# Layer-norm statistics of the edge-sorting phase moved from VectorE to ScalarE accumulations

A Trainium2 kernel in raw Bass, reviewed for correctness before it was run.

## The reference

~~~python
import numpy as np
import jax
import jax.numpy as jnp
def _softmax(x, axis=-1):
    return jax.nn.softmax(x, axis=axis)
def _gelu(x):
    return jax.nn.gelu(x, approximate=True)
def _silu(x):
    return jax.nn.silu(x)
def _sigmoid(x):
    return jax.nn.sigmoid(x)
def _layernorm(x, axis=-1, eps=1e-05):
    m = jnp.mean(x, axis=axis, keepdims=True)
    v = jnp.var(x, axis=axis, keepdims=True)
    return (x - m) / jnp.sqrt(v + eps)
def _scatter_add(tgt, idx, src, axis=0):
    return tgt.at[idx].add(src)
def _segment_sum(src, seg, n):
    return jax.ops.segment_sum(src, seg, n)
kernel_name = 'mk_gnn_ffn_d1_gnn_r8_95a2b8'
def setup_inputs(seed: int=0):
    np.random.seed(seed)
    _w = jnp.asarray
    def _rec_inputs():
        import jax
        import jax.numpy as jnp
        _gk = jax.random.key(seed)
        x = -0.0002117 + 1 * jax.random.normal(jax.random.fold_in(_gk, 1), (12500, 256), jnp.float32)
        src = jax.random.randint(jax.random.fold_in(_gk, 2), (200000,), 0, 12500, jnp.int32)
        dst = jax.random.randint(jax.random.fold_in(_gk, 3), (200000,), 0, 12500, jnp.int32)
        _o = jnp.argsort(dst, stable=True)
        src = src[_o]
        dst = dst[_o]
        edge_weight = jax.random.uniform(jax.random.fold_in(_gk, 12), (200000,), jnp.float32, 0.0, 1)
        return (x, src, dst, edge_weight)
    x, src, dst, edge_weight = _rec_inputs()
    def _L0_gnn_setup():
        import jax, jax.numpy as jnp
        import numpy as np
        N = 12500
        E = 400000
        DI = 256
        DO = 256
        BN_EPS = 1e-05
        def _bn_relu(h, gamma, beta):
            mean = jnp.mean(h, axis=0)
            var = jnp.var(h, axis=0)
            hn = (h - mean) * jax.lax.rsqrt(var + BN_EPS)
            return jax.nn.relu(hn * gamma + beta)
        key = jax.random.key(seed)
        ks = jax.random.split(key, 6)
        x = jax.random.normal(ks[0], (N, DI), dtype=jnp.float32)
        edge_row = jax.random.randint(ks[1], (E,), 0, N, dtype=jnp.int32)
        edge_col = jax.random.randint(ks[2], (E,), 0, N, dtype=jnp.int32)
        edge_vals = jnp.ones((E,), dtype=jnp.float32)
        eps = jnp.zeros((1,), dtype=jnp.float32)
        W1 = jax.random.normal(ks[3], (DI, DO), dtype=jnp.float32) * 0.05
        b1 = jnp.zeros((DO,), dtype=jnp.float32)
        g1 = jnp.ones((DO,), dtype=jnp.float32)
        be1 = jnp.zeros((DO,), dtype=jnp.float32)
        W2 = jax.random.normal(ks[4], (DO, DO), dtype=jnp.float32) * 0.05
        b2 = jnp.zeros((DO,), dtype=jnp.float32)
        g2 = jnp.ones((DO,), dtype=jnp.float32)
        be2 = jnp.zeros((DO,), dtype=jnp.float32)
        return {'x': x, 'edge_row': edge_row, 'edge_col': edge_col, 'edge_vals': edge_vals, 'eps': eps, 'W1': W1, 'b1': b1, 'g1': g1, 'be1': be1, 'W2': W2, 'b2': b2, 'g2': g2, 'be2': be2}
    _L0_gnn_all = _L0_gnn_setup()
    _L0_gnn_in = {k: v for k, v in _L0_gnn_all.items() if k in ('eps', 'W1', 'b1', 'g1', 'be1', 'W2', 'b2', 'g2', 'be2')}
    del _L0_gnn_all
    def _L0_ffn_setup():
        import jax, jax.numpy as jnp
        import numpy as np
        C = 256
        HID = 1024
        E = 8
        TEMP = 1.0
        key = jax.random.key(seed)
        ks = jax.random.split(key, 7)
        x = jax.random.normal(ks[0], (8, 2048, C), dtype=jnp.float32)
        W1 = jax.random.normal(ks[1], (C, HID), dtype=jnp.float32) * 0.02
        b1 = jnp.zeros((HID,), dtype=jnp.float32)
        Wg = jax.random.normal(ks[2], (HID, E), dtype=jnp.float32) * 0.02
        bg = jnp.zeros((E,), dtype=jnp.float32)
        Wd = jax.random.normal(ks[3], (E, HID, C), dtype=jnp.float32) * 0.02
        bd = jnp.zeros((E, C), dtype=jnp.float32)
        return {'x': x, 'W1': W1, 'b1': b1, 'Wg': Wg, 'bg': bg, 'Wd': Wd, 'bd': bd}
    _L0_ffn_all = _L0_ffn_setup()
    _L0_ffn_in = {k: v for k, v in _L0_ffn_all.items() if k in ('W1', 'b1', 'Wg', 'bg', 'Wd', 'bd')}
    del _L0_ffn_all
    return {'x': x, 'src': src, 'dst': dst, 'edge_weight': edge_weight, 'L0_gnn_eps': _L0_gnn_in['eps'], 'L0_gnn_W1': _L0_gnn_in['W1'], 'L0_gnn_b1': _L0_gnn_in['b1'], 'L0_gnn_g1': _L0_gnn_in['g1'], 'L0_gnn_be1': _L0_gnn_in['be1'], 'L0_gnn_W2': _L0_gnn_in['W2'], 'L0_gnn_b2': _L0_gnn_in['b2'], 'L0_gnn_g2': _L0_gnn_in['g2'], 'L0_gnn_be2': _L0_gnn_in['be2'], 'L0_ffn_W1': _L0_ffn_in['W1'], 'L0_ffn_b1': _L0_ffn_in['b1'], 'L0_ffn_Wg': _L0_ffn_in['Wg'], 'L0_ffn_bg': _L0_ffn_in['bg'], 'L0_ffn_Wd': _L0_ffn_in['Wd'], 'L0_ffn_bd': _L0_ffn_in['bd']}
def reference(x, src, dst, edge_weight, L0_gnn_eps, L0_gnn_W1, L0_gnn_b1, L0_gnn_g1, L0_gnn_be1, L0_gnn_W2, L0_gnn_b2, L0_gnn_g2, L0_gnn_be2, L0_ffn_W1, L0_ffn_b1, L0_ffn_Wg, L0_ffn_bg, L0_ffn_Wd, L0_ffn_bd):
    import jax
    import jax.numpy as jnp
    def _L0_gnn_ref(x, edge_row, edge_col, edge_vals, eps, W1, b1, g1, be1, W2, b2, g2, be2):
        import jax, jax.numpy as jnp
        import numpy as np
        N = 12500
        E = 400000
        DI = 256
        DO = 256
        BN_EPS = 1e-05
        def _bn_relu(h, gamma, beta):
            mean = jnp.mean(h, axis=0)
            var = jnp.var(h, axis=0)
            hn = (h - mean) * jax.lax.rsqrt(var + BN_EPS)
            return jax.nn.relu(hn * gamma + beta)
        n = x.shape[0]
        msgs = edge_vals[:, None] * x[edge_col]
        agg = jax.ops.segment_sum(msgs, edge_row, num_segments=n)
        h = (1.0 + eps[0]) * x + agg
        h = _bn_relu(h @ W1 + b1, g1, be1)
        h = _bn_relu(h @ W2 + b2, g2, be2)
        return h
    def _L0_ffn_ref(x, W1, b1, Wg, bg, Wd, bd):
        import jax, jax.numpy as jnp
        import numpy as np
        C = 256
        HID = 1024
        E = 8
        TEMP = 1.0
        orig_shape = x.shape
        xf = x.reshape(-1, orig_shape[-1])
        H = jax.nn.gelu(xf @ W1 + b1, approximate=False)
        probs = jax.nn.softmax((H @ Wg + bg) / TEMP, axis=-1)
        assign = jnp.argmax(probs, axis=-1)
        out = jnp.zeros_like(xf)
        for e in range(Wd.shape[0]):
            y = H @ Wd[e] + bd[e]
            sel = (assign == e)[:, None]
            out = out + jnp.where(sel, probs[:, e:e + 1] * y, 0.0)
        return out.reshape(orig_shape)
    x = x + _L0_gnn_ref(_layernorm(x, axis=-1), src, dst, edge_weight, L0_gnn_eps, L0_gnn_W1, L0_gnn_b1, L0_gnn_g1, L0_gnn_be1, L0_gnn_W2, L0_gnn_b2, L0_gnn_g2, L0_gnn_be2)
    x = x + _L0_ffn_ref(_layernorm(x, axis=-1)[None], L0_ffn_W1, L0_ffn_b1, L0_ffn_Wg, L0_ffn_bg, L0_ffn_Wd, L0_ffn_bd)[0]
    return x
_drawn_inputs = setup_inputs
def setup_inputs(seed=0):
    import zlib
    import numpy as np
    out = dict(_drawn_inputs(seed))
    spreads = {'L0_gnn_b1': (0.0, 0.8),
     'L0_gnn_g1': (1.0, 0.2),
     'L0_gnn_be1': (0.0, 0.1),
     'L0_gnn_b2': (0.0, 0.8),
     'L0_gnn_g2': (1.0, 0.2),
     'L0_gnn_be2': (0.0, 0.1),
     'L0_ffn_b1': (0.0, 0.706),
     'L0_ffn_bg': (0.0, 0.489),
     'L0_ffn_bd': (0.0, 0.692)}
    factors = {'L0_ffn_W1': 3.259, 'L0_ffn_Wg': 3.452, 'L0_ffn_Wd': 3.99}
    for name, (base, spread) in spreads.items():
        noise = np.random.default_rng([zlib.crc32(name.encode()), seed]).standard_normal(out[name].shape)
        drawn = base * np.exp(spread * noise) if base else spread * noise
        out[name] = jnp.asarray(drawn.astype(out[name].dtype))
    for name, factor in factors.items():
        out[name] = (out[name] * factor).astype(out[name].dtype)
    return out
~~~

## The kernel before

This version passed the check below.

Parts that the change does not touch are left out, as marked.

~~~python
from contextlib import ExitStack
import concourse.bass as bass
from concourse import mybir
F32 = mybir.dt.float32
F32R = mybir.dt.float32r
F16 = mybir.dt.float16
BF16 = mybir.dt.bfloat16
I32 = mybir.dt.int32
ALU = mybir.AluOpType
ACT = mybir.ActivationFunctionType
AX = mybir.AxisListType
P = 128
N = 12500
E = 200000
D = 256
DH = D // P
HID = 1024
KC = HID // P
NE = 8
EPS = 1e-5
CH = 4
CN = CH * P
NCH = -(-N // CN)
NPAD = NCH * CN
LAST = NCH - 1
GT = 14
T2 = GT // 2
GE = GT * P
NG = -(-E // GE)
GLAST = E - (NG - 1) * GE
NBK = -(-N // P)
NB = NBK + 1
RUN = 4
QS = 4
RUNS = QS * P
QJ = QS * RUN
VALS = 5
SORTED = VALS * QJ
BATCH = 28
NBATCH = NG // BATCH
PITCH = 256
ROW = D + 4
ROW_ID = D
ROW_W = D + 1
PIECE = RUN * ROW
MAXRUNS = NG * RUNS
CAPR = 608
CROWS = CAPR * RUN
CJ = CROWS // P
CA = 10
NO_SOURCE = 127 * P
FAR = float(1 << 20)
SCALE = 2048.0
CAP = -(-(N + 2 * (P - 1)) // 8) * 8
PAIRS_E = NE // 2
NOWHERE = PAIRS_E * CAP
STRAY = NOWHERE + P
REGION_ROWS = STRAY + CN
PAY_X = HID
PAY_GATE = HID + D
PAY_TOKEN = PAY_GATE + NE
PAY = PAY_TOKEN + 4
NO_TOKEN = 1 << 20
TTILES = N // P + NE
RESIDUAL_AT = 0
TURN_LOGITS_AT = 1
CHOOSE_AT = 1
MOMENTS_AT = 2
COUNT_AT = 3
PLACE_AT = 3
NORMALISE_AT = 4
XN_AT = 5
# ... lines 73 to 85 left out
ROOT_GUESS = float(0x5F3759DF)
def inverse_root(dve, steps, v, root, work, variance):
    steps.link(dve.tensor_scalar(v, variance, EPS, None, ALU.add))
    steps.link(dve.tensor_scalar(root.bitcast(I32), v.bitcast(I32), 1, None, ALU.arith_shift_right))
    steps.link(dve.tensor_scalar(root.bitcast(I32), root.bitcast(I32), -1.0, ROOT_GUESS, ALU.mult, ALU.add))
# ... lines 91 to 94 left out
class Memory:
    def __init__(self, nc, ctx, phase):
        self.nc, self.ctx, self.phase = nc, ctx, phase
    def sb(self, name, shape, dt=F32):
        return self.ctx.enter_context(self.nc.sbuf_tensor(f"{self.phase}_{name}", shape, dt))
    def ps(self, name, shape, dt=F32):
        return self.ctx.enter_context(self.nc.psum_tensor(f"{self.phase}_{name}", shape, dt))
    def sem(self, name):
        return self.ctx.enter_context(self.nc.semaphore(f"{self.phase}_{name}"))
def later(i, by):
    return not isinstance(i, int) or i >= by
class Constants:
    def __init__(self, m):
# ... lines 108 to 131 left out
        self.below = m.sb("below", [P, P])
        self.change = m.sb("change", [P, P])
        self.rank = m.sb("rank", [P, P], BF16)
        self.only = m.sb("only", [P, BATCH - 1 + P], BF16)
        self.spread = m.sb("spread", [P, BATCH, P], F16)
        self.far = m.sb("far", [P, 1])
        self.bucket = m.sb("bucket", [P, NG, GT], BF16)
        self.vals = m.sb("vals", [P, NG, T2, VALS, 2], BF16)
        self.row = m.sb("row", [P, NG, GT], BF16)
        self.slot = m.sb("slot", [P, NG * T2, VALS, 2], BF16)
        self.dest = m.sb("dest", [P, NG, QS], I32)
        self.run_node = m.sb("run_node", [P, NG, QS])
        self.first = m.sb("first", [NB, NG])
        self.bases = m.sb("bases", [1, NG], I32)
    def bucket_pairs(self, i):
        return self.bucket[:, ds(i, 1), :].rearrange("p o (a u) -> p (o a) u", u=2)
def sort_edges(nc, c, k, x, src, dst, weight, gnn_eps, plain):
    with ExitStack() as ctx:
        m = Memory(nc, ctx, "sort")
        xt = m.sb("xt", [P, 2, CH, D])
        xn = m.sb("xn", [P, 2, CH, D])
        stats = m.sb("stats", [P, CH, 6])
        mv = m.sb("mv", [P, 2, CH, 2])
        var = m.sb("var", [P, CH, 1])
        std = m.sb("std", [P, 2, CH, 1])
        rstd = m.sb("rstd", [P, 2, CH, 1])
        lift = m.sb("lift", [P, 2, CH, 1])
        eps_in = m.sb("eps_in", [P, 1])
        hot = m.sb("hot", [P, BATCH, T2, NB, 2], BF16)
        least = m.sb("least", [NG, 1])
        most = m.sb("most", [NG, 1])
        strange = m.sb("strange", [NG, 1])
        ramp = m.sb("ramp", [P, P], I32)
        line = m.sb("line", [P, P], I32)
        down = m.sb("down", [P, 1], I32)
        rev = m.sb("rev", [P, NE], I32)
        of_bucket = m.sb("of_bucket", [P, NB, 2], I32)
        of_row = m.sb("of_row", [P, P, 2], I32)
        of_run = m.sb("of_run", [P, RUNS], I32)
        run = m.sb("run", [P, QS], I32)
        only = m.sb("only", [P, BATCH - 1 + P], I32)
        equal = m.sb("equal", [P, P])
        tiles = m.sb("tiles", [BATCH, T2, NB, 2])
        pairs = m.sb("pairs", [BATCH, T2, NB])
        upto = m.sb("upto", [BATCH, T2 + 1, NB])
# ... lines 177 to 194 left out
        reached = m.sb("reached", [NB, 2, RUNS], BF16)
        dest = m.sb("dest", [P, NG, QS])
        raised = m.sb("raised", [P, 1])
        banks = m.ps("banks", [P, 2, 8, PITCH])
        ranks, counts = banks[:, 0], banks[:, 1]
        turned = banks.rearrange("p s (b h) f -> p s b (h f)", h=2)
        wide = counts.rearrange("p b f -> p (b f)").rearrange("p (g c) -> p g c", c=16)
        quarters = wide[:, 0:NG, :].rearrange("p g (q v) -> p g q v", v=4)
        raw = hot[:].rearrange("p g a b u -> p (g a b u)")
        nsrc, ndst, nw, nbits, nf = (raw[0:NG, 2 * GE * n:2 * GE * (n + 1)].bitcast(dt)
                                     for n, dt in enumerate((I32, I32, F32, I32, F32)))
        flat = raw[0:NG, 10 * GE:16 * GE].rearrange("p (a e) -> p a e", a=1 + VALS)
        spread = raw[:, 16 * GE:16 * GE + 2 * BATCH * P].bitcast(I32).rearrange("p (a m) -> p a m", a=BATCH)
        x_in = [m.sem(f"x_in{s}") for s in range(2)]
        edge_in = m.sem("edge_in")
        bases_in = m.sem("bases_in")
        eps_sem = m.sem("eps_in")
        pads_set = m.sem("pads_set")
        slot_set = m.sem("slot_set")
        iotas = m.sem("iotas")
        consts = m.sem("consts")
        var_ready = m.sem("var_ready")
        std_ready = m.sem("std_ready")
        norm_ready = m.sem("norm_ready")
        xn_ready = m.sem("xn_ready")
        stored = [m.sem(f"stored{s}") for s in range(2)]
        flat_ready = m.sem("flat_ready")
        col_done = m.sem("col_done")
        col_kept = m.sem("col_kept")
        hot_ready = m.sem("hot_ready")
        counted = m.sem("counted")
        need_ready = m.sem("need_ready")
        need_turned = m.sem("need_turned")
        runs_ready = m.sem("runs_ready")
        first_done = m.sem("first_done")
        offset_ready = m.sem("offset_ready")
        ranked = m.sem("ranked")
        reduced = m.sem("reduced")
        asked = m.sem("asked")
        answered = m.sem("answered")
        reached_ready = m.sem("reached_ready")
        placed = m.sem("placed")
        steps_sem = c.steps
# ... lines 238 to 240 left out
        COLS = 1 + VALS
        MOST = 96
        HALVES = ((0, 4), (4, T2))
        def chunk(t, i):
            return t[ds(i * CN, CN), :].rearrange("(j p) f -> p j f", p=P)
        with nc.Block() as block:
            @block.sync
            def _(sp):
# ... lines 249 to 257 left out
                def load(i, s):
                    sp.dma_start(xt[:, s, :, :], chunk(x, i)).then_inc(x_in[s], 16)
                def store(i, s):
                    sp.wait_ge(xn_ready, i + 1)
                    sp.dma_start(chunk(plain, i), xn[:, s]).then_inc(stored[s], 16)
                load(0, 0)
# ... lines 264 to 270 left out
                with sp.Fori(1, LAST // 2, 1) as i:
                    for s in range(2):
                        sp.wait_ge(xn_ready, 2 * i + s - 1)
                        load(2 * i + s, s)
                        store(2 * i + s - 2, s)
                sp.wait_ge(slot_set, 1)
                full = (N - LAST * CN) // P
                part = (N - LAST * CN) % P
                sp.dma_start(xt[:, 0, 0:full, :],
                             x[LAST * CN:LAST * CN + full * P, :].rearrange("(j p) f -> p j f", p=P)).then_inc(x_in[0], 16)
                sp.dma_start(xt[0:part, 0, full, :], x[N - part:N, :]).then_inc(x_in[0], 16)
                for i in range(LAST - 2, NCH):
                    store(i, i % 2)
# ... lines 284 to 294 left out
                pool.iota(of_run[:], [[1, RUNS]], base=0, channel_multiplier=0).then_inc(iotas, 1)
                pool.iota(run[:], [[P, QS]], base=0, channel_multiplier=1).then_inc(iotas, 1)
                pool.iota(only[:], [[1, BATCH - 1 + P]], base=1 - BATCH, channel_multiplier=0).then_inc(iotas, 1)
                pool.wait_ge(iotas, 9)
                pool.memset(nsrc[MOST:NG, :], NO_SOURCE).then_inc(pads_set, 1)
                pool.memset(nw[MOST:NG, :], 0.0).then_inc(pads_set, 1)
                pool.wait_ge(pads_set, 2)
                pool.iota(spread, [[1, BATCH], [0, P]], base=0, channel_multiplier=-1).then_inc(iotas, 1)
            @block.scalar
            def _(act):
                def keep_column(a):
                    act.wait_ge(col_done, a + 1)
                    for b in range(4):
                        tiles = min(4, GT - 4 * b)
                        from_ps = turned[:, a % 2, b, 0:tiles * NG].rearrange("p (a u g) -> p g a u", u=2, g=NG)
                        if a == 0:
                            to = k.bucket[:, :, 4 * b:4 * b + tiles].rearrange("p g (a u) -> p g a u", u=2)
                        else:
                            to = k.vals[:, :, 2 * b:2 * b + tiles // 2, a - 1, :]
                        ins = act.activation(to, from_ps, ACT.Copy)
                    ins.then_inc(col_kept, 1)
                def turn(i, s, before):
                    act.wait_ge(var_ready, i + 1)
                    act.activation(std[:, s], var[:], ACT.Sqrt).then_inc(std_ready, 1)
                    act.wait_ge(norm_ready, i + 1)
                    if later(i, 2):
                        act.wait_ge(stored[s], 16 * before)
                        act.sem_inc(act_turn, 1)
                    for j in range(CH):
                        ins = act.activation(xn[:, s, j, :], xt[:, s, j, :], ACT.Identity,
                                             scale=rstd[:, s, j, 0:1], bias=lift[:, s, j, 0:1])
                    ins.then_inc(xn_ready, 1)
                for a in range(COLS):
                    keep_column(a)
                turn(0, 0, 0)
                turn(1, 1, 0)
                with act.Fori(1, LAST // 2, 1) as i:
                    turn(2 * i, 0, i)
                    turn(2 * i + 1, 1, i)
                turn(LAST, 0, LAST // 2)
                def reach(i, s):
                    if later(i, 2):
                        act.wait_ge(placed, i - 1)
                    act.activation(reached[:, s, :], k.of_run[0:NB, :], ACT.Sign, bias=edge[:, i:i + 1]).then_inc(reached_ready, 1)
                act.wait_ge(asked, 6)
                for n in range(NG):
                    reach(n, n % 2)
            @block.vector
            def _(dve):
                steps = Steps(dve, steps_sem)
                dve.wait_ge(iotas, 9)
                dve.tensor_scalar(c.ident[:], ramp[:], 0.0, None, ALU.is_equal)
                dve.tensor_scalar(k.ident16[:], ramp[:], 0.0, None, ALU.is_equal).then_inc(consts, 1)
                dve.tensor_scalar(c.after[:], ramp[:], 0.0, None, ALU.is_gt)
                dve.tensor_scalar(k.below[:], ramp[:], 0.0, None, ALU.is_gt)
                dve.tensor_copy(c.line[:], line[:])
                dve.tensor_copy(k.down[:], down[:])
                dve.tensor_copy(c.rev[:], rev[:])
                dve.memset(c.ones16[:], 1.0)
                dve.memset(k.ones[:], 1.0)
                dve.memset(upto[:, 0, :], 0.0)
                steps.link(dve.memset(offset[:], 0.0))
                dve.tensor_copy(k.of_bucket[:], of_bucket[:])
                dve.tensor_copy(k.of_row[:], of_row[:])
                dve.tensor_copy(k.of_slot[:], of_row[:, 0:QJ, :])
                dve.tensor_copy(k.of_run[:], of_run[:])
                dve.tensor_copy(k.run[:], run[:])
                steps.link(dve.tensor_scalar(k.far[:], down[:], float(NBK), FAR, ALU.is_equal, ALU.mult))
                dve.tensor_scalar(k.only[:], only[:], 0.0, None, ALU.is_equal)
                steps.link(dve.tensor_scalar(equal[:], ramp[:], 1.0, None, ALU.is_equal))
                steps.link(dve.tensor_tensor(k.change[:], c.ident[:], equal[:], ALU.subtract))
                steps.link(dve.tensor_scalar(k.change[:], k.change[:], 0.5, None, ALU.mult))
                dve.scalar_tensor_tensor(k.change[:, 0:1], k.far[:], 0.5 / FAR, k.change[:, 0:1], ALU.mult, ALU.add)
                steps.link(dve.tensor_scalar(equal[:], c.ident[:], SCALE, None, ALU.mult))
                steps.link(dve.tensor_tensor(k.rank[:], equal[:], k.below[:], ALU.add))
                dve.wait_ge(edge_in, 16 * 10)
                steps.restart()
                steps.link(dve.tensor_scalar(nbits, nsrc, 7, None, ALU.arith_shift_right))
                dve.tensor_copy(flat[:, 0], nbits).then_inc(flat_ready, 1)
                steps.link(dve.tensor_scalar(nsrc, nsrc, P - 1, None, ALU.bitwise_and))
                steps.link(dve.tensor_copy(nf, ndst))
                dve.tensor_copy(flat[:, 2], nsrc)
                steps.link(dve.tensor_copy(least[:], nf[:, 0:1]))
                steps.link(dve.tensor_scalar(nf, nf, least[:, 0:1], None, ALU.subtract))
                dve.tensor_copy(flat[:, 1], nf).then_inc(flat_ready, 2)
                steps.link(dve.tensor_copy(flat[:, 3], nw))
                dve.sem_inc(flat_ready, 1)
                dve.tensor_reduce(most[:], nf, AX.X, ALU.max)
                steps.link(dve.tensor_reduce(least[:], nf, AX.X, ALU.min))
                steps.link(dve.tensor_tensor(nw, nw, flat[:, 3], ALU.subtract))
                steps.link(dve.tensor_copy(flat[:, 4], nw))
                dve.sem_inc(flat_ready, 1)
                steps.link(dve.tensor_tensor(nw, nw, flat[:, 4], ALU.subtract))
                steps.link(dve.tensor_copy(flat[:, 5], nw))
                dve.sem_inc(flat_ready, 1)
                dve.wait_ge(iotas, 10)
                dve.tensor_scalar(k.spread[:], spread, 0.0, None, ALU.is_equal)
                steps.link(dve.tensor_scalar(most[:], most[:], float(P - 1), None, ALU.is_gt))
                steps.link(dve.scalar_tensor_tensor(strange[:], least[:], 0.0, most[:], ALU.is_lt, ALU.add))
                def moments(i, s):
                    steps.restart()
                    if i == LAST:
                        dve.wait_ge(xn_ready, LAST)
                        dve.memset(xt[:, 0], 0.0).then_inc(slot_set, 1)
                    dve.wait_ge(x_in[s], 16 * (i // 2 + 1 + (i == LAST)))
                    for j in range(CH):
                        last = dve.bn_stats(stats[:, j, :], xt[:, s, j, :])
                    steps.link(last)
                    for j in range(CH):
                        last = dve.bn_aggr(mv[:, s, j, :], stats[:, j, :])
                    steps.link(last)
                    dve.tensor_scalar(var[:], mv[:, s, :, 1:2], EPS, None, ALU.add).then_inc(var_ready, 1)
                def scales(i, s):
                    dve.wait_ge(std_ready, i + 1)
                    if i >= 2:
                        dve.wait_ge(xn_ready, i - 1)
                    steps.link(dve.reciprocal(rstd[:, s], std[:, s]))
                    dve.scalar_tensor_tensor(lift[:, s], mv[:, s, :, 0:1], -1.0, rstd[:, s], ALU.mult, ALU.mult).then_inc(norm_ready, 1)
                def buckets(n):
                    if n >= BATCH:
                        dve.wait_ge(ranked, 2 * (n - BATCH + 1))
                    dve.tensor_tensor(hot[:, n % BATCH], k.bucket_pairs(n).unsqueeze(2).to_broadcast([P, T2, NB, 2]),
                                      k.of_bucket[:].unsqueeze(1).to_broadcast([P, T2, NB, 2]),
                                      ALU.is_equal).then_inc(hot_ready, 1)
                    i, phase = divmod(n, 4)
                    if i < NCH and phase == 0:
                        moments(i, i % 2)
                    if i < NCH and phase == 2:
                        scales(i, i % 2)
                def offsets(b):
                    steps.restart()
                    mine = slice(b * BATCH, (b + 1) * BATCH)
                    dve.wait_ge(counted, (b + 1) * BATCH)
                    steps.link(dve.tensor_copy(tiles[:].rearrange("g a b u -> g a (b u)"), counts[0:BATCH, 0:T2, 0:2 * NB]))
                    steps.link(dve.tensor_tensor(pairs[:], tiles[:, :, :, 0], tiles[:, :, :, 1], ALU.add))
                    for a in range(T2):
                        steps.link(dve.tensor_tensor(upto[:, a + 1, :], upto[:, a, :], pairs[:, a, :], ALU.add))
                    steps.link(dve.tensor_scalar(need_i[:], upto[:, T2, :], float(RUN - 1), None, ALU.add))
                    steps.link(dve.tensor_scalar(need_i[:], need_i[:], 2, None, ALU.arith_shift_right))
                    dve.tensor_copy(need[:], need_i[:]).then_inc(need_ready, 1)
                    dve.wait_ge(need_turned, b + 1)
                    dve.tensor_copy(runs[:, mine], ranks[0:NB, 0, 0:BATCH]).then_inc(runs_ready, 1)
                    dve.wait_ge(first_done, b + 1)
                    dve.tensor_copy(k.first[:, mine], ranks[0:NB, 4, 0:BATCH])
                    steps.link(dve.tensor_scalar(base[:], ranks[0:BATCH, 2, 0:NB], float(RUN), 1.0 - SCALE, ALU.mult, ALU.add))
                    steps.link(dve.tensor_tensor(pairs[:], upto[:, 0:T2, :], base[:].unsqueeze(1).to_broadcast([BATCH, T2, NB]), ALU.add))
                    dve.tensor_copy(offset[0:BATCH, :, :, 0], pairs[:])
                    dve.tensor_tensor(offset[0:BATCH, :, :, 1], pairs[:], tiles[:, :, :, 0], ALU.add).then_inc(offset_ready, 1)
# ... lines 443 to 515 left out
            def _(pe):
# ... lines 517 to 580 left out
                for b in range(NBATCH):
# ... lines 582 to 585 left out
                    for n in range(b * BATCH, (b + 1) * BATCH):
                        rank(n)
                        if b == NBATCH - 1:
                            for r in range(NG // BATCH):
                                put(n % BATCH * (NG // BATCH) + r, r % 2)
                        if n % BATCH > 0 and n - 1 + BATCH < NG:
                            count(n - 1 + BATCH)
                    if (b + 2) * BATCH <= NG:
                        count((b + 2) * BATCH - 1)
def send_messages(nc, c, k, plain, messages):
    SLOTS = 4
    with ExitStack() as ctx:
# ... lines 598 to 640 left out
        TURNS = NG // SLOTS
# ... lines 642 to 650 left out
        def is_last(i):
            return isinstance(i, int) and i == NG - 1
        with nc.Block() as block:
            @block.sync
# ... lines 655 to 687 left out
            def _(dve):
# ... lines 689 to 731 left out
                def group(i, s, turn):
                    steps.restart()
                    picks(i, 0)
                    rest(i, s)
                    if not isinstance(i, int) or i + 2 < NG:
                        rows_of(i + 2, s % 2)
                    picks(i, 1)
                    if not isinstance(i, int) or i + 2 < NG:
                        slots_of(i + 2, s % 2)
                    if not is_last(i):
                        meta(i + 1, (s + 1) % SLOTS, (s + 1) % 2, turn if s + 1 < SLOTS else turn + 1)
                for i in range(2):
# ... lines 744 to 748 left out
            def _(pe):
# ... lines 750 to 764 left out
                def cast(i, d, h):
                    if h == 0:
                        pe.wait_ge(localT_ready, i + 1)
                    if h == 1 or later(i, 1):
                        pe.wait_ge(pick_ready, 2 * i + h)
                    for b in range(QJ // 2):
                        ins = pe.matmul(ps_local[:, b, :], k.spread[:, h * (QJ // 2) + b, :], localT[:, d, :], start=True, stop=True)
                    ins.then_inc(cast_done, 1)
                def gather(i, s, turn, q):
                    if q == 0:
                        pe.wait_ge(rest_ready, i + 1)
                    if q % 2 == 0:
                        pe.wait_ge(pick_ready, 2 * i + q // 2 + 1)
                    if q >= 2 or later(i, 1):
                        pe.wait_ge(kept, QS * i + q - 1)
                    for a in range(RUN):
# ... lines 781 to 784 left out
                def group(i, s, turn):
                    prev = (i - 1, (s - 1) % SLOTS, turn if s > 0 else turn - 1)
                    cast(i, s % 2, 0)
                    if later(i, 1):
                        gather(*prev, 2)
                    if not is_last(i):
                        sort(i + 1, (s + 1) % 2)
                    if later(i, 1):
# ... lines 793 to 804 left out
            def _(act):
                def keep(i, s, turn, q):
                    if q == 0 and later(i, SLOTS):
                        act.wait_ge(sent[s], 16 * QS * turn)
                    act.wait_ge(gathered, QS * i + q + 1)
                    act.activation(msg[:, s, q, :, 0:D], ps_msg[:, q % 2, :, :], ACT.Copy).then_inc(kept, 1)
                def take(i, d):
                    act.wait_ge(sorted_, i + 1)
                    if later(i, 2):
                        act.wait_ge(turned, i - 1)
                        act.wait_ge(meta_ready, i - 1)
                    act.activation(local[:, d, :], ps_found[:, 0:QJ], ACT.Copy).then_inc(local_ready, 1)
                    act.activation(found[:, d], ps_found[:, 0:SORTED].rearrange("p (v q) -> p v q", q=QJ), ACT.Copy).then_inc(found_ready, 1)
                def take_turned(i, d):
                    act.wait_ge(turned, i + 1)
                    if later(i, 2):
                        act.wait_ge(cast_done, 2 * (i - 1))
                    act.activation(localT[0:QJ, d, :], ps_turned[0:QJ, 0:P], ACT.Copy).then_inc(localT_ready, 1)
                def high(i, s, turn):
                    act.wait_ge(window_in[s], 16 * (turn + 1))
                    if later(i, 2):
                        act.wait_ge(gathered, QS * (i - 1))
                    act.sem_inc(act_turn, 1)
                    act.activation(parts[:, s % 2, 0, :], window[:, s, :], ACT.Copy).then_inc(high_ready, 1)
                def group(i, s, turn):
                    prev = (i - 1, (s - 1) % SLOTS, turn if s > 0 else turn - 1)
# ... lines 831 to 847 left out
def collect(nc, c, src, dst, weight, plain, messages, hid):
    with ExitStack() as ctx:
# ... lines 850 to 884 left out
        HALVES = ((0, CA), (CA, CJ))
# ... lines 886 to 913 left out
        with nc.Block() as block:
# ... lines 915 to 1061 left out
            def _(act):
                general = act.value_load(c.flag[0:1, 0:1], min_val=0, max_val=1)
                def bucket(b, u, i):
                    act.wait_ge(turned, b + 1)
                    act.sem_inc(act_turn, 1)
                    act.activation(place(i, u), turned_sums(u % 2), ACT.Copy).then_inc(kept, 1)
                def slow_bucket(b, u, i):
                    act.wait_ge(bucket_turned, 1)
                    act.sem_clear(bucket_turned)
                    act.activation(place(i, u), turned_sums(0), ACT.Copy).then_inc(bucket_kept, 1)
                with act.If(general):
                    buckets_in_turn(act, slow_bucket)
                with act.Else():
                    all_buckets(act, bucket)
def linear(nc, c, w1, b1, g1, be1, w2, b2, g2, be2, hid, scale, shift):
    with ExitStack() as ctx:
        m = Memory(nc, ctx, "lin")
# ... lines 1079 to 1101 left out
        with nc.Block() as block:
# ... lines 1103 to 1110 left out
            def _(dve):
# ... lines 1112 to 1119 left out
                def affine(a, sc, sh, base):
# ... lines 1121 to 1125 left out
                    steps.link(ins)
                    dve.tensor_scalar(tmp[:], mv[:, :, 1], EPS, None, ALU.add).then_inc(var_ready, 1)
                    dve.wait_ge(std_ready, a + 1)
                    steps.link(dve.reciprocal(tmp[:], std[:]))
                    steps.link(dve.tensor_tensor(sc[:], tmp[:], vec[:, a, 1, :], ALU.mult))
# ... lines 1131 to 1169 left out
            def _(act):
                act.wait_ge(params_in, 16 * 2 * (1 + 3 * DH))
                def keep_first(i, s):
                    act.wait_ge(hid_done, DH * (i + 1))
                    act.sem_inc(act_turn, 1)
                    for o in range(DH):
                        act.activation(columns(i, o), ps_h[:, s, o, :], ACT.Identity,
                                       bias=vec[:, 0, 0, o:o + 1]).then_inc(hid_ready, 1)
                def keep_second(i, s):
                    for o in range(DH):
                        act.wait_ge(hid_done, DH * (NCH + i) + o + 1)
                        act.sem_inc(act_turn, 1)
                        act.activation(columns(i, o), ps_h[:, s, o, :], ACT.Identity,
                                       bias=vec[:, 1, 0, o:o + 1]).then_inc(hid_ready, 1)
                def norm(i, s):
                    act.wait_ge(hid_done, DH * (NCH + i - 1))
# ... lines 1186 to 1195 left out
                keep_first(LAST, 0)
                act.wait_ge(var_ready, 1)
                act.activation(std[:], tmp[:], ACT.Sqrt).then_inc(std_ready, 1)
                act.wait_ge(norm_ready, 1)
                norm(0, 1)
                with act.Fori(0, LAST // 2, 1) as i:
# ... lines 1202 to 1205 left out
                keep_second(LAST, 1)
                act.wait_ge(var_ready, 2)
                act.activation(std[:], tmp[:], ACT.Sqrt).then_inc(std_ready, 1)
def gate(nc, c, x, w1, b1, wg, bg, wd, hid, expert_w, scale, shift, regions, ends):
    with ExitStack() as ctx:
# ... lines 1211 to 1289 left out
        PARAMS = 3 + KC
# ... lines 1291 to 1301 left out
        with nc.Block() as block:
            @block.sync
            def _(sp):
                def load(i):
                    if later(i):
                        sp.wait_ge(residual_ready, i)
                    sp.dma_start(xt[:, 0, :], x[ds(i * CN, P), :]).then_inc(x_in, 16)
                    if is_last(i):
                        part = N - LAST * CN - P
                        sp.dma_start(xt[0:part, 1, :], x[N - part:N, :]).then_inc(x_in, 16)
                    else:
                        sp.dma_start(xt[:, 1:CH, :], x[ds(i * CN + P, CN - P), :].rearrange("(j p) f -> p j f", p=P)).then_inc(x_in, 16)
                load(0)
                sp.dma_start(w_in_pay, w1.rearrange("(k p) o -> p k o", p=P)).then_inc(params_in, 16)
# ... lines 1316 to 1332 left out
            def _(pool):
# ... lines 1334 to 1336 left out
                def send(i, s):
# ... lines 1338 to 1340 left out
                    for j in range(CH):
# ... lines 1342 to 1345 left out
                        ).then_inc(sent[s], 16)
                def chunk(i, s, before):
                    if later(i):
                        send(i - 1, 1 - s)
                    if later(i, 2):
                        pool.wait_ge(sent[s], 16 * CH * before)
                    pool.wait_ge(residual_ready, i + 1)
                    pool.sem_inc(pool_turn, 1)
# ... lines 1354 to 1359 left out
            def _(act):
# ... lines 1361 to 1369 left out
                def keep_xnT(i, s):
                    act.wait_ge(xn_turned, i + 1)
                    act.activation(xnT_hi[:, s], ps_x[:].rearrange("p c f -> p (c f)").rearrange("p (k n) -> p k n", k=DH),
                                   ACT.Copy).then_inc(xnT_hi_ready, 1)
                def keep_logits(i):
                    act.wait_ge(logit_sum, i + 1)
                    if later(i):
                        act.wait_ge(logit_done, i)
                        act.sem_inc(act_turn, 1)
                    act.activation(gT[:], ps_g[0:2 * NE, :], ACT.Copy).then_inc(logit_kept, 1)
                def chunk(i, s, before):
                    if not is_last(i):
                        second_output(i + 1)
                    for k in range(KC):
                        act.wait_ge(h_done, KC * i + k + 1)
                        act.sem_inc(act_turn, 1)
                        act.activation(act_h[:, k % 2, :], ps_h[:, k % 2, :], ACT.Gelu, bias=b_sb[:, k:k + 1])
                        act.activation(act_hi[:, k % 2, :], ps_h[:, k % 2, :], ACT.Gelu, bias=b_sb[:, k:k + 1]).then_inc(h_ready, 1)
                        if k == 0 and later(i):
                            keep_logits(i - 1)
# ... lines 1390 to 1396 left out
            def _(dve):
# ... lines 1398 to 1413 left out
                def residual(i, s):
                    dve.wait_ge(x_in, 32 * (i + 1))
                    dve.wait_ge(turned_back, i + 1)
                    if later(i, 2):
                        dve.wait_ge(x2_copied, i - 1)
                    steps.link(dve.tensor_tensor(x2[:, s], xt[:], ps_x[:], ALU.add))
                    dve.sem_inc(residual_ready, 1)
                def moments(i, s):
                    for j in range(CH):
                        ins = dve.bn_stats(stats[:, j, :], x2[:, s, j, :])
# ... lines 1424 to 1428 left out
                def normalise(i, s):
                    if later(i):
                        dve.wait_ge(xn_turned, i)
                    for j in range(CH):
                        ins = dve.tensor_scalar(xn[:, j, :], x2[:, s, j, :], mv[:, j, 0:1],
                                                rstd[:, j, 0:1], ALU.subtract, ALU.mult)
                    ins.then_inc(xn_ready, 1)
                def keep_xnT_rest(i, s):
                    dve.wait_ge(xnT_hi_ready, i + 1)
# ... lines 1438 to 1440 left out
                def keep_rest(i, k):
                    dve.wait_ge(h_ready, KC * i + k + 1)
                    dve.sem_inc(dve_turn, 1)
                    dve.tensor_tensor(act_lo[:, k % 2, :], act_h[:, k % 2, :], act_hi[:, k % 2, :].bitcast(F32),
                                      ALU.subtract).then_inc(act_lo_ready, 1)
                def keep_back(i, s, k, before):
                    if k == 0 and later(i, 2):
                        dve.wait_ge(sent[s], 16 * CH * before)
                    dve.wait_ge(back_done, KC * i + k + 1)
                    dve.tensor_copy(pay[:, s, :, k * P:(k + 1) * P], ps_b[:, k % 2, :, :]).then_inc(back_ready, 1)
# ... lines 1451 to 1466 left out
                def find_places(i, s):
# ... lines 1468 to 1479 left out
                    dve.sem_inc(where_ready, 1)
                def chunk(i, s, before):
                    steps.restart()
                    for k in range(KC):
# ... lines 1484 to 1515 left out
            def _(pe):
# ... lines 1517 to 1525 left out
                def turn_xn(i):
                    pe.wait_ge(xn_ready, i + 1)
                    flat = ps_x[:].rearrange("p c f -> p (c f)")
                    for k in range(DH):
# ... lines 1530 to 1557 left out
                def count(i):
# ... lines 1559 to 1567 left out
                    ins.then_inc(place_done, 1)
                def chunk(i, s, before):
                    for k in range(KC):
                        if k == 0:
# ... lines 1572 to 1603 left out
def experts(nc, c, w_sb, bd, regions, ends, out):
    SLOTS = 6
    with ExitStack() as ctx:
# ... lines 1607 to 1655 left out
        U = SLOTS
        FULL = TTILES // U
# ... lines 1658 to 1671 left out
        with nc.Block() as block:
# ... lines 1673 to 1705 left out
            def _(act):
                for e in range(NE):
                    act.activation(w_hi[:, e], w_sb[:, e], ACT.Copy).then_inc(w_hi_ready, 1)
                for n in range(2 * NE):
                    if n >= 2:
                        act.wait_ge(w_split, n - 1)
                    act.activation(part(n), half_of(w_sb, n), ACT.Copy).then_inc(part_ready, 1)
                def tile(i, u, turn):
                    s = u % 2
                    act.wait_ge(turned, i + 1)
                    if later(i, 2):
                        act.wait_ge(y_done, i - 1)
                    act.activation(hT_hi[:, s], ps_t[:, s], ACT.Copy).then_inc(hT_hi_ready, 1)
                    if later(i, 2):
                        act.wait_ge(res_ready, i - 1)
                    act.activation(expd[:, s, :], pay[:, u % SLOTS, PAY_GATE:PAY_GATE + NE], ACT.Exp,
                                   accum_out=total[:, s, :]).then_inc(total_ready, 1)
                all_tiles(act, tile)
            @block.vector
            def _(dve):
# ... lines 1726 to 1766 left out
                def tile(i, u, turn):
# ... lines 1768 to 1777 left out
                    dve.tensor_copy(token[:, s, :], pay[:, u % SLOTS, PAY_TOKEN:PAY_TOKEN + 1])
                    dve.wait_ge(total_ready, i + 1)
                    dve.sem_inc(dve_turn, 1)
                    steps.link(dve.reciprocal(prob[:, s, :], total[:, s, :]))
# ... lines 1782 to 1820 left out
def gnn_ffn(nc, x, src, dst, edge_weight, gnn_eps, gnn_w1, gnn_b1, gnn_g1, gnn_be1, gnn_w2, gnn_b2, gnn_g2, gnn_be2,
            ffn_w1, ffn_b1, ffn_wg, ffn_bg, ffn_wd, ffn_bd, out):
    plain = nc.dram_tensor("node_rows", [NPAD, D], F32).ap()
    messages = nc.dram_tensor("messages", [(MAXRUNS + CAPR) * RUN, ROW], F32).ap()
    regions = nc.dram_tensor("regions", [REGION_ROWS, PAY], F32).ap()
# ... lines 1826 to 1843 left out
_INS = ['x', 'src', 'dst', 'edge_weight', 'L0_gnn_eps', 'L0_gnn_W1', 'L0_gnn_b1', 'L0_gnn_g1', 'L0_gnn_be1',
        'L0_gnn_W2', 'L0_gnn_b2', 'L0_gnn_g2', 'L0_gnn_be2', 'L0_ffn_W1', 'L0_ffn_b1', 'L0_ffn_Wg', 'L0_ffn_bg',
        'L0_ffn_Wd', 'L0_ffn_bd']
def kernel(**inputs):
# ... lines 1848 to 1852 left out
    for name in _INS:
        a = _np.ascontiguousarray(inputs[name])
        arrays[f"in_{name}_dram"] = a
        args.append(nc.dram_tensor(f"in_{name}_dram", a.shape, mybir.dt.from_np(a.dtype), kind="ExternalInput").ap())
    args.append(nc.dram_tensor("out_0_dram", [N, D], F32, kind="ExternalOutput").ap())
# ... lines 1858 to 1860 left out
~~~

## The change

The sorting phase normalises node rows beside the edge sort, and VectorE is its busiest engine. The change takes `bn_stats` and `bn_aggr` off VectorE. ScalarE now sums each row with a `Copy` activation and its accumulator output, then sums squared deviations with `Square`, and the square root applies 1/D and epsilon in one instruction. Row totals are taken one chunk ahead, and VectorE is left with only a few [P, CH] operations per chunk.

~~~diff
--- before.py
+++ after.py
@@ -149,11 +149,13 @@
     with ExitStack() as ctx:
         m = Memory(nc, ctx, "sort")
         xt = m.sb("xt", [P, 2, CH, D])
         xn = m.sb("xn", [P, 2, CH, D])
-        stats = m.sb("stats", [P, CH, 6])
-        mv = m.sb("mv", [P, 2, CH, 2])
-        var = m.sb("var", [P, CH, 1])
+        unused = m.sb("unused", [P, D])
+        total_x = m.sb("total_x", [P, 2, CH, 1])
+        mean = m.sb("mean", [P, 2, CH, 1])
+        squares = m.sb("squares", [P, 2, CH, 1])
+        eps = m.sb("eps", [P, 1])
         std = m.sb("std", [P, 2, CH, 1])
         rstd = m.sb("rstd", [P, 2, CH, 1])
         lift = m.sb("lift", [P, 2, CH, 1])
         eps_in = m.sb("eps_in", [P, 1])
@@ -212,9 +214,12 @@
         pads_set = m.sem("pads_set")
         slot_set = m.sem("slot_set")
         iotas = m.sem("iotas")
         consts = m.sem("consts")
-        var_ready = m.sem("var_ready")
+        eps_set = m.sem("eps_set")
+        total_ready = m.sem("total_ready")
+        mean_ready = m.sem("mean_ready")
+        squares_ready = m.sem("squares_ready")
         std_ready = m.sem("std_ready")
         norm_ready = m.sem("norm_ready")
         xn_ready = m.sem("xn_ready")
         stored = [m.sem(f"stored{s}") for s in range(2)]
@@ -312,11 +317,22 @@
                         else:
                             to = k.vals[:, :, 2 * b:2 * b + tiles // 2, a - 1, :]
                         ins = act.activation(to, from_ps, ACT.Copy)
                     ins.then_inc(col_kept, 1)
+                def totals_of(i, s, before):
+                    act.wait_ge(x_in[s], 16 * (before + 1 + (isinstance(i, int) and i == LAST)))
+                    for j in range(CH):
+                        ins = act.activation(unused[:], xt[:, s, j, :], ACT.Copy, accum_out=total_x[:, s, j, :])
+                    ins.then_inc(total_ready, 1)
                 def turn(i, s, before):
-                    act.wait_ge(var_ready, i + 1)
-                    act.activation(std[:, s], var[:], ACT.Sqrt).then_inc(std_ready, 1)
+                    if not isinstance(i, int) or i < LAST:
+                        totals_of(i + 1, 1 - s, before + s)
+                    act.wait_ge(mean_ready, i + 1)
+                    for j in range(CH):
+                        ins = act.activation(unused[:], xt[:, s, j, :], ACT.Square, bias=mean[:, s, j, :], accum_out=squares[:, s, j, :])
+                    ins.then_inc(squares_ready, 1)
+                    act.wait_ge(squares_ready, i + 1)
+                    act.activation(std[:, s], squares[:, s], ACT.Sqrt, scale=1.0 / D, bias=eps[:, 0:1]).then_inc(std_ready, 1)
                     act.wait_ge(norm_ready, i + 1)
                     if later(i, 2):
                         act.wait_ge(stored[s], 16 * before)
                         act.sem_inc(act_turn, 1)
@@ -325,8 +341,10 @@
                                              scale=rstd[:, s, j, 0:1], bias=lift[:, s, j, 0:1])
                     ins.then_inc(xn_ready, 1)
                 for a in range(COLS):
                     keep_column(a)
+                act.wait_ge(eps_set, 1)
+                totals_of(0, 0, 0)
                 turn(0, 0, 0)
                 turn(1, 1, 0)
                 with act.Fori(1, LAST // 2, 1) as i:
                     turn(2 * i, 0, i)
@@ -349,8 +367,9 @@
                 dve.tensor_scalar(k.below[:], ramp[:], 0.0, None, ALU.is_gt)
                 dve.tensor_copy(c.line[:], line[:])
                 dve.tensor_copy(k.down[:], down[:])
                 dve.tensor_copy(c.rev[:], rev[:])
+                dve.memset(eps[:], EPS).then_inc(eps_set, 1)
                 dve.memset(c.ones16[:], 1.0)
                 dve.memset(k.ones[:], 1.0)
                 dve.memset(upto[:, 0, :], 0.0)
                 steps.link(dve.memset(offset[:], 0.0))
@@ -390,36 +409,30 @@
                 dve.wait_ge(iotas, 10)
                 dve.tensor_scalar(k.spread[:], spread, 0.0, None, ALU.is_equal)
                 steps.link(dve.tensor_scalar(most[:], most[:], float(P - 1), None, ALU.is_gt))
                 steps.link(dve.scalar_tensor_tensor(strange[:], least[:], 0.0, most[:], ALU.is_lt, ALU.add))
-                def moments(i, s):
+                def means(i, s):
                     steps.restart()
                     if i == LAST:
-                        dve.wait_ge(xn_ready, LAST)
+                        dve.wait_ge(xn_ready, LAST - 1)
                         dve.memset(xt[:, 0], 0.0).then_inc(slot_set, 1)
-                    dve.wait_ge(x_in[s], 16 * (i // 2 + 1 + (i == LAST)))
-                    for j in range(CH):
-                        last = dve.bn_stats(stats[:, j, :], xt[:, s, j, :])
-                    steps.link(last)
-                    for j in range(CH):
-                        last = dve.bn_aggr(mv[:, s, j, :], stats[:, j, :])
-                    steps.link(last)
-                    dve.tensor_scalar(var[:], mv[:, s, :, 1:2], EPS, None, ALU.add).then_inc(var_ready, 1)
+                    dve.wait_ge(total_ready, i + 1)
+                    dve.tensor_scalar(mean[:, s], total_x[:, s], -1.0 / D, None, ALU.mult).then_inc(mean_ready, 1)
                 def scales(i, s):
                     dve.wait_ge(std_ready, i + 1)
                     if i >= 2:
                         dve.wait_ge(xn_ready, i - 1)
                     steps.link(dve.reciprocal(rstd[:, s], std[:, s]))
-                    dve.scalar_tensor_tensor(lift[:, s], mv[:, s, :, 0:1], -1.0, rstd[:, s], ALU.mult, ALU.mult).then_inc(norm_ready, 1)
+                    dve.tensor_tensor(lift[:, s], mean[:, s], rstd[:, s], ALU.mult).then_inc(norm_ready, 1)
                 def buckets(n):
                     if n >= BATCH:
                         dve.wait_ge(ranked, 2 * (n - BATCH + 1))
                     dve.tensor_tensor(hot[:, n % BATCH], k.bucket_pairs(n).unsqueeze(2).to_broadcast([P, T2, NB, 2]),
                                       k.of_bucket[:].unsqueeze(1).to_broadcast([P, T2, NB, 2]),
                                       ALU.is_equal).then_inc(hot_ready, 1)
                     i, phase = divmod(n, 4)
                     if i < NCH and phase == 0:
-                        moments(i, i % 2)
+                        means(i, i % 2)
                     if i < NCH and phase == 2:
                         scales(i, i % 2)
                 def offsets(b):
                     steps.restart()
~~~

## The check

The check is the build for the chip, then a run in the instruction-level simulator with its race detector on. The run must end, and the outputs must be finite and agree with the reference within bounds. The ways it can end:

A. it passes
B. a data race: two accesses to the same memory (SBUF, PSUM or DRAM) that nothing orders, a PSUM bank conflict among them
C. a semaphore race: a wait that different increments can meet, or an increment or clear that is not ordered with a wait and can change what the wait sees
D. deadlock or hang: instructions wait on each other for ever, whether the build finds the cycle, the simulator stops, or the run times out
E. NaN or inf turns up in an output or on the way
F. wrong values: finite, but they differ from the reference by more than the check allows
G. a read of memory that was never written or still holds another tile's data, or an access out of bounds
H. the build refuses the kernel: no space, an operand or instruction that the hardware rules do not allow, or a check of the builder such as low-precision accumulation
I. the chip stops the program with an error

## The review, before the run

**Sizes.** `NCH` is 25, `LAST` is 24 and `NG` is 112. The ScalarE and SP loops `Fori(1, LAST // 2, 1)` run i = 1..11. Even chunks use slot 0 of `xt`. Chunk 24 is loaded by two DMAs, after `sp.wait_ge(slot_set, 1)`.

**Order of waits round the last chunk (least trusted).** `turn(i)` now begins with `totals_of(i + 1, 1 - s, before + s)`, so finishing chunk i first requires chunk i+1 to be loaded. For chunks up to 23 this is harmless. SP loads chunk i+1 once `xn_ready` reaches i, which `turn(i - 1)` supplies.

Chunk 24 differs because VectorE takes part in its load. In the loop's last trip, `turn(2 * i + 1, 1, i)` is `turn(23, 1, 11)`. The index is a loop value, so the guard `not isinstance(i, int) or i < LAST` is true and `totals_of(24, 0, 12)` runs. It waits for `x_in[0]` at 16 * 13 = 208. Chunks 0, 2, ..., 22 give 12 * 16 = 192, so ScalarE stops until a DMA of chunk 24 lands.

SP issues those DMAs only after `slot_set`. Its only increment is the memset in `means(24)`, which VectorE reaches in `buckets(96)`. Before that, `buckets(94)` runs `scales(23)`, whose first line is `dve.wait_ge(std_ready, i + 1)`, that is 24. The 24th increment of `std_ready` is the `Sqrt` of `turn(23)`, which stands after `totals_of(24)` in ScalarE's stream.

The cycle is closed:
- ScalarE waits for `x_in[0]`.
- SP waits for `slot_set`.
- VectorE waits for `std_ready`.
- ScalarE would supply `std_ready` only after its own wait.

Lowering the memset's wait from `LAST` to `LAST - 1` removes the direct loop through `xn_ready`, and 23 does protect chunk 22's slot. It does not help, because `scales(23)` comes first on VectorE. The calls of `buckets` are in left-out lines; any increasing order of n gives this result.

**Count for the two-part load.** The term `isinstance(i, int) and i == LAST` is false inside the loop, and the only totals of chunk 24 are issued there. The wait is therefore 208 where both DMAs need 224. The Trainium skill's DMA page says increments of DMAs in flight on one semaphore can fill each other's count. ScalarE could read rows still being written. This second fault is hidden behind the stop above.

**Reuse of the small buffers.**
- `mean[:, s]`: `means(i)` waits `total_ready` i+1, which follows the `Square` reads of chunk i-2 on ScalarE. Safe.
- `total_x[:, s]`: rewritten in `turn(i - 1)`, after `turn(i - 2)` waited on `mean_ready`. Safe.
- `squares`: the `Sqrt` is guarded by `act.wait_ge(squares_ready, i + 1)`. Safe.
- `std`: its reader `scales(i - 2)` is ordered by `norm_ready`. Safe.
- `rstd` and `lift`: `scales(i)` keeps `dve.wait_ge(xn_ready, i - 1)`. Safe.
- `eps`: memset with `eps_set`, awaited before `totals_of(0, 0, 0)`. Safe.
- `unused`: consecutive writes from ScalarE with no semaphore, never read. The Trainium skill's ScalarE queue is strict FIFO, so a report is unlikely but possible.

**Other waits on `x_in`.** `turn(0)` needs `x_in[1]` at 16 and `turn(1)` needs `x_in[0]` at 32. Trip i needs `x_in[1]` at 16(i+1), then `x_in[0]` at 16(i+2). All are right through chunk 23.

**Numerics.** `mean` holds the negated mean, so `Square` with that bias gives (x - mean)². `Sqrt` with `scale=1.0 / D` and the epsilon bias gives the standard deviation. `lift` is the negated mean times `rstd`. These are right, and the centred sum avoids cancellation.

**Shapes and space.** Accumulator and bias operands are [P, 1]. `experts` already uses `accum_out` without clearing it first. The added SBUF is about 1 KiB per partition and three more semaphores, so refusal is unlikely.

**Chances.** A 3%, B 5%, C 4%, D 84%, E 0.5%, F 1%, G 0.5%, H 2%, I 0%.

Forecast: D

## The result

The version failed with a data race.

~~~text
RaceCondition: Single-core race (core 0)
WRITE(sort_unused) without proper synchronization with prior op WRITE(sort_unused) which is Activation instruction #25, but this WRITE is only synchronized with Activation instructions through #16.
Prior Instruction I-177 : ACT Activation wait:S[sort_x_in0]>=16 out=[dt.float32@sort_unused_set:[[256, 128], [1, 256]], dt.float32@sort_total_x_set:[[8, 128], [1, 1]]] in=[dt.float32@sort_xt_set:[[2048, 128], [1, 256]], 0, 1, 0] func=ActivationFunctionType.Copy 
Current Instruction I-178 : ACT Activation out=[dt.float32@sort_unused_set:[[256, 128], [1, 256]], dt.float32@sort_total_x_set+1:[[8, 128], [1, 1]]] in=[dt.float32@sort_xt_set+256:[[2048, 128], [1, 256]], 0, 1, 0] func=ActivationFunctionType.Copy 
~~~

## The repair

A later version passed the same check. Against the failing version:

~~~diff
--- before.py
+++ after.py
@@ -144,19 +144,18 @@
         self.first = m.sb("first", [NB, NG])
         self.bases = m.sb("bases", [1, NG], I32)
     def bucket_pairs(self, i):
         return self.bucket[:, ds(i, 1), :].rearrange("p o (a u) -> p (o a) u", u=2)
 def sort_edges(nc, c, k, x, src, dst, weight, gnn_eps, plain):
     with ExitStack() as ctx:
         m = Memory(nc, ctx, "sort")
         xt = m.sb("xt", [P, 2, CH, D])
         xn = m.sb("xn", [P, 2, CH, D])
-        unused = m.sb("unused", [P, D])
         total_x = m.sb("total_x", [P, 2, CH, 1])
         mean = m.sb("mean", [P, 2, CH, 1])
         squares = m.sb("squares", [P, 2, CH, 1])
         eps = m.sb("eps", [P, 1])
         std = m.sb("std", [P, 2, CH, 1])
         rstd = m.sb("rstd", [P, 2, CH, 1])
         lift = m.sb("lift", [P, 2, CH, 1])
         eps_in = m.sb("eps_in", [P, 1])
         hot = m.sb("hot", [P, BATCH, T2, NB, 2], BF16)
@@ -313,43 +312,41 @@
                         tiles = min(4, GT - 4 * b)
                         from_ps = turned[:, a % 2, b, 0:tiles * NG].rearrange("p (a u g) -> p g a u", u=2, g=NG)
                         if a == 0:
                             to = k.bucket[:, :, 4 * b:4 * b + tiles].rearrange("p g (a u) -> p g a u", u=2)
                         else:
                             to = k.vals[:, :, 2 * b:2 * b + tiles // 2, a - 1, :]
                         ins = act.activation(to, from_ps, ACT.Copy)
                     ins.then_inc(col_kept, 1)
                 def totals_of(i, s, before):
+                    if later(i, 2):
+                        act.wait_ge(stored[s], 16 * before)
+                        act.sem_inc(act_turn, 1)
                     act.wait_ge(x_in[s], 16 * (before + 1 + (isinstance(i, int) and i == LAST)))
                     for j in range(CH):
-                        ins = act.activation(unused[:], xt[:, s, j, :], ACT.Copy, accum_out=total_x[:, s, j, :])
+                        ins = act.activation(xn[:, s, j, :], xt[:, s, j, :], ACT.Copy, accum_out=total_x[:, s, j, :])
                     ins.then_inc(total_ready, 1)
                 def turn(i, s, before):
-                    if not isinstance(i, int) or i < LAST:
-                        totals_of(i + 1, 1 - s, before + s)
+                    totals_of(i, s, before)
                     act.wait_ge(mean_ready, i + 1)
                     for j in range(CH):
-                        ins = act.activation(unused[:], xt[:, s, j, :], ACT.Square, bias=mean[:, s, j, :], accum_out=squares[:, s, j, :])
+                        ins = act.activation(xn[:, s, j, :], xt[:, s, j, :], ACT.Square, bias=mean[:, s, j, :], accum_out=squares[:, s, j, :])
                     ins.then_inc(squares_ready, 1)
                     act.wait_ge(squares_ready, i + 1)
                     act.activation(std[:, s], squares[:, s], ACT.Sqrt, scale=1.0 / D, bias=eps[:, 0:1]).then_inc(std_ready, 1)
                     act.wait_ge(norm_ready, i + 1)
-                    if later(i, 2):
-                        act.wait_ge(stored[s], 16 * before)
-                        act.sem_inc(act_turn, 1)
                     for j in range(CH):
                         ins = act.activation(xn[:, s, j, :], xt[:, s, j, :], ACT.Identity,
                                              scale=rstd[:, s, j, 0:1], bias=lift[:, s, j, 0:1])
                     ins.then_inc(xn_ready, 1)
                 for a in range(COLS):
                     keep_column(a)
                 act.wait_ge(eps_set, 1)
-                totals_of(0, 0, 0)
                 turn(0, 0, 0)
                 turn(1, 1, 0)
                 with act.Fori(1, LAST // 2, 1) as i:
                     turn(2 * i, 0, i)
                     turn(2 * i + 1, 1, i)
                 turn(LAST, 0, LAST // 2)
                 def reach(i, s):
                     if later(i, 2):
                         act.wait_ge(placed, i - 1)
~~~

## Which parts matter

Each of these was run through the same check:

- only the part of the repair at lines 322 to 331 (from `act.wait_ge(x_in[s], 16 * (before + 1 + (isinstance(i, int) and i == L`) of the failing version: failed with a data race ("RaceCondition: Single-core race (core 0) / WRITE(sort_xn) without proper synchronization with prior op WRITE(sort_xn) which is Activation instruction #25, but this WRITE is only synchronized with Activation instructions through #16. / Prior Instruction I-177 : ACT Activation wait:S[sort_x_in0]>=16 out=[dt.float32@sort_xn_set:[[2048, 128], [1, 256]], dt.float32@sort_total_x_set:[[8, 128], [1, 1]]] in=[dt.float32@sort_xt_set:[[2048, 128], [1, 256]], 0, 1, 0] func=ActivationFunctionType.Copy ")
- only the part of the repair at lines 336 to 338 (from `if later(i, 2):`) of the failing version: failed with a data race, as before
- only the part of the repair at lines 346 to 346 (from `totals_of(0, 0, 0)`) of the failing version: failed with a data race, as before
- the repair without its part at lines 153 to 153 (from `unused = m.sb("unused", [P, D])`) of the failing version: passed the check
- the repair without its part at lines 336 to 338 (from `if later(i, 2):`) of the failing version: passed the check
- the repair without its part at lines 346 to 346 (from `totals_of(0, 0, 0)`) of the failing version: failed with a data race ("RaceCondition: Single-core race (core 0) / WRITE(sort_xn) without proper synchronization with prior op WRITE(sort_xn) which is Activation instruction #25, but this WRITE is only synchronized with Activation instructions through #16. / Prior Instruction I-177 : ACT Activation wait:S[sort_x_in0]>=16 out=[dt.float32@sort_xn_set:[[2048, 128], [1, 256]], dt.float32@sort_total_x_set:[[8, 128], [1, 1]]] in=[dt.float32@sort_xt_set:[[2048, 128], [1, 256]], 0, 1, 0] func=ActivationFunctionType.Copy ")

## Why

**Fault.** In the failing version `totals_of` issues four activations in a row:

`ins = act.activation(unused[:], xt[:, s, j, :], ACT.Copy, accum_out=total_x[:, s, j, :])`

The input and the accumulator output move with `j`. The main output does not: every trip writes the same [P, D] bytes of `unused`. Only the last activation carries `.then_inc(total_ready, 1)`, and ScalarE waits on nothing between the trips.

**The message.** I-177 waits for `S[sort_x_in0]>=16` and writes `sort_total_x` at offset 0. That is j = 0 of `totals_of(0, 0, 0)`. I-178 reads `sort_xt` at +256 and writes `sort_total_x` at +1. That is j = 1 of the same call. Both write `sort_unused` with the same pattern.

The count agrees. `keep_column` issues four activations for each of six columns, 24 in all, so the first `Copy` is Activation #25. The checker credits ScalarE with completions through #16 only, which is four columns' worth. Nothing ScalarE waited on shows #25 finished, so the second write counts as unordered. The path that ordered ScalarE behind #16 runs through left-out lines.

The same fault recurs further on. The four `Square` activations in `turn` also share `unused`. In `turn(0)`, `totals_of(1, 1, 0)` writes `unused` again before any wait that covers the first call's totals. Widening `unused` to one slice per `j` would therefore leave writes that cross calls (not run).

**What removes it.** Lines 322 to 331 send the `Copy` and `Square` results to `xn[:, s, j, :]`, a separate slice per `j`. They also make `turn` call `totals_of(i, s, before)` for its own chunk.

The three writers of a slice are then ordered:
- The `Square` follows `act.wait_ge(mean_ready, i + 1)`, which VectorE grants only after `total_ready`.
- The final `Identity` follows `norm_ready`, which stands behind `std_ready` and `squares_ready`.
- The next `Copy` into the slot follows `act.wait_ge(stored[s], 16 * before)`, now placed before the `Copy` because the `Copy` overwrites `xn`.

This gives the writes real order and separate places. It does not merely hide them from the checker.

Line 346 is needed as well. With the opening `totals_of(0, 0, 0)` left in, the run still fails, now on `sort_xn`, with I-177 as the prior write. `turn(0, 0, 0)` makes the same call again, so chunk 0's first slice is written twice with no wait between that covers the first write; the only one, on `x_in[0]`, is already met. The current instruction is not printed, so that pairing is read from the code.

Applied alone, lines 322 to 331, lines 336 to 338 and line 346 each fail. Removing `unused` at line 153, or the old `stored` wait at lines 336 to 338, is not needed: the repair without either one passes. Leaving out both together is not run.

**Not settled.** The review's cycle was never reached. In code order on ScalarE, the `x_in[0]` wait for chunk 24 stands before the `Sqrt` of chunk 23. On VectorE, `scales(23)` waits for that `Sqrt` before `means(24)` can raise `slot_set`. SP needs `slot_set` before it loads chunk 24. The printed lines support the cycle if `buckets` is called in rising order. No run removed the race and kept the look-ahead, so whether it would hang is not run. The repair drops the look-ahead, so chunk 24's totals come from `turn(LAST, 0, LAST // 2)`, whose integer index also restores the wait for 224.

## On a chip

The reported overwrite by itself should do no harm on a chip: nothing in the change reads `unused`, and each accumulator output goes to its own column. This rests on the code; the ScalarE queue being strict FIFO, per the Trainium skill's PSUM page, points the same way. The look-ahead cycle would be a separate harm, and it is not run.

## The review in hindsight

The review found the right place and chose another letter. Its line on `unused` says "consecutive writes from ScalarE with no semaphore, never read. The Trainium skill's ScalarE queue is strict FIFO, so a report is unlikely but possible." It held it likely that issue order on one engine counts as order for the race detector, or that a buffer nobody reads is exempt.

The code argued against the first assumption. The new lines put `act.wait_ge(squares_ready, i + 1)` before the `Sqrt`, a wait by ScalarE on its own increment. Most of VectorE's dependent steps in the printed lines are chained through `steps.link`. A kernel that pays for same-engine waits elsewhere suggests the checker demands them.

Time order was missed too. The overlap arises in the first two activations on chunk 0, while the suspected hang needs chunk 23, so a race there had to surface first.

The cycle argument is careful and agrees with the printed lines, but no run tested it. The point about 208 against 224 for chunk 24 is also sound arithmetic.

## What to carry to other kernels

When an instruction is run only for its accumulator output, check its main output as carefully as a live one: two such writes to the same bytes by ScalarE or VectorE need a wait or an explicit drain between them for the race detector, even on one in-order engine and even if nobody reads them. Give each such write its own place, and check that the next write to that place, from a later call too, is ordered by a wait that covers the earlier one. After redirecting the output, look for calls that now write the new place twice. When several faults are suspected, weigh first the one the run reaches first.
